# A change to a kernel

A Trainium2 kernel in raw Bass. Each change is traced through the code before it is run; then its result is given, and at the end why.

## The inputs

From the reference program:

~~~python
kernel_name = 'mk_gnn_preln_d2_gnn_r8_997d68'
~~~

The reference program's inputs, by name, type and shape:

~~~text
x: float32 [6250, 128]
src: int32 [100000]
dst: int32 [100000]
edge_attr_128: float32 [100000, 128]
L0_gnn_W1: float32 [2, 128, 128]
L0_gnn_b1: float32 [2, 128]
L0_gnn_gamma: float32 [2, 128]
L0_gnn_beta: float32 [2, 128]
L0_gnn_W2: float32 [2, 128, 128]
L0_gnn_b2: float32 [2, 128]
L1_gnn_w1a: float32 [128, 128]
L1_gnn_b1a: float32 [128]
L1_gnn_w1b: float32 [128, 128]
L1_gnn_b1b: float32 [128]
L1_gnn_eps1: float32 []
L1_gnn_w2a: float32 [128, 128]
L1_gnn_b2a: float32 [128]
L1_gnn_w2b: float32 [128, 128]
L1_gnn_b2b: float32 [128]
L1_gnn_eps2: float32 []
~~~

## The kernel

This version passes the check below. Parts that the changes do not touch are left out, as marked.

~~~python
from contextlib import ExitStack
from itertools import accumulate, groupby
from math import sqrt
import concourse.bass as bass
from concourse import mybir
ALU = mybir.AluOpType
ACT = mybir.ActivationFunctionType
AX_X = mybir.AxisListType.X
F32 = mybir.dt.float32
I32 = mybir.dt.int32
I16 = mybir.dt.int16
F16 = mybir.dt.float16
BF16 = mybir.dt.bfloat16
P = 128
NODES = 6250
EDGES = 100000
D = 128
EPP = 4
SUP = P * EPP
SUPERS = -(-EDGES // SUP)
TAIL_START = EDGES - SUP
OVERLAP = SUPERS * SUP - EDGES
SLOTS = 4
TURNS = SUPERS // SLOTS
HALVES = (range(0, 2), range(2, SLOTS))
WINDOWS = len(HALVES)
PAIRED = SUPERS // 2
WIN = 160
BLOCKS = -(-NODES // P)
PADDED = BLOCKS * P
ACC = PADDED + WIN
GB = 4
GROUPS = -(-BLOCKS // GB)
FIRST = P
SECOND = SUPERS - FIRST
LAST_BLOCK = NODES - (BLOCKS - 1) * P
SKIP = 34
COUNTED = SKIP * SLOTS
CHUNKS = COUNTED * EPP
CW = 30
CB = BLOCKS * CW
CBANKS = -(-CB // 512)
IOTA = CB + CB % 2
def unit_sizes():
    sizes, c = [], 0
    while c < CHUNKS:
        n = 1
        while n < 16 and c + n < CHUNKS:
            a, b = c * P / EDGES, (c + n + 1) * P / EDGES
            degree = EDGES / (NODES * (a + b))
            if NODES * (b * b - a * a) + 1 + 0.8 * sqrt((n + 1) * P) / degree > CW - 1:
                break
            n += 1
        sizes.append(n)
        c += n
    return sizes
UNIT_SIZES = unit_sizes()
UNITS = len(UNIT_SIZES)
UNIT_END = list(accumulate(UNIT_SIZES))
UNIT_OF = [k for k, n in enumerate(UNIT_SIZES) for _ in range(n)]
UNIT_RUNS = []
for n, same in groupby(range(UNITS), key=lambda k: UNIT_SIZES[k]):
    same = list(same)
    UNIT_RUNS.append((same[0], len(same), UNIT_END[same[0]] - n, n))
KEPT_TURNS = TURNS - SKIP
LEFT_PAIRS = KEPT_TURNS // 2
UPG = 17
KEPT = (LEFT_PAIRS + 1) * UPG
RING = 3
CELL_RING = 8
EDGE_TURNS = 2 * TURNS
LAYER_UNITS = [min(range(UNITS), key=lambda k: abs(2 * UNIT_END[k] - CHUNKS)) + 1, UNITS]
LAYER_CHUNKS = [0] + [UNIT_END[k - 1] for k in LAYER_UNITS]
COUNT_TURNS = TURNS - 2
def turn_chunks(n):
    layer, k = divmod(n, TURNS)
    c0, c1 = LAYER_CHUNKS[layer], LAYER_CHUNKS[layer + 1]
    at = [c0 + (c1 - c0) * min(max(t - 1, 0), COUNT_TURNS) // COUNT_TURNS for t in (k, k + 1)]
    return range(at[0], at[1])
def turn_units(n):
    return [UNIT_OF[c] for c in turn_chunks(n) if c + 1 in UNIT_END]
def hots(n):
    return sum(len(turn_chunks(t)) > 0 for t in range(n + 1))
MOST_CHUNKS = max(len(turn_chunks(n)) for n in range(EDGE_TURNS))
SPLIT = [(0, 13), (13, 25), (25, 37), (37, BLOCKS)]
HALF_B = SPLIT[1][1]
PARTS = 3
LN_EPS = 1e-5
BN_EPS = 1e-5
LAYERS = 4
assert SUPERS % SLOTS == 0 and OVERLAP % EPP == 0 and SECOND <= P
assert FIRST <= COUNTED < SUPERS and UNITS == KEPT and KEPT_TURNS % 2 == 1 and SKIP % 2 == 0
assert CBANKS == 3 and MOST_CHUNKS < CELL_RING and UPG * CW <= 512 and EPP * D == 512
def group_blocks(g):
    return range(g * GB, min((g + 1) * GB, BLOCKS))
def group_cols(g):
    return g * GB * P, len(group_blocks(g)) * P
def real_cols(g):
    c0, n = group_cols(g)
    return min(n, NODES - c0)
def gnn_kernel(nc, x, src, dst, edge_attr, W1, b1, gamma, beta, W2, b2,
               w1a, b1a, w1b, b1b, eps1, w2a, b2a, w2b, b2b, eps2, out):
    with ExitStack() as ctx:
        ctx.enter_context(nc.allow_non_contiguous_dma(reason="columns of biases"))
        def sb(name, shape, dt=F32):
            return ctx.enter_context(nc.sbuf_tensor(name, shape, dt))
        def sem(name):
            return ctx.enter_context(nc.semaphore(name))
        count_store = nc.dram_tensor("count_store", [KEPT, P, CB], F16, kind="Internal").ap()
        table = nc.dram_tensor("node_table", [PADDED, D], F32, kind="Internal").ap()
        ident = sb("ident", [P, P])
        iota_c = sb("iota_c", [P, IOTA], I16)
        round_off = sb("round_off", [P, BLOCKS])
        ones_row = sb("ones_row", [1, P])
        w_first = sb("w_first", [P, LAYERS, D])
        w_second = sb("w_second", [P, LAYERS, D])
        bias_first = sb("bias_first", [P, LAYERS])
# ... lines 118 to 147 left out
        cell_all = sb("cell_all", [P, CHUNKS])
        src_lo_all = sb("src_lo_all", [P, CHUNKS])
        rows_x = sb("rows_x", [P, BLOCKS, D])
        rows_h = sb("rows_h", [P, BLOCKS, D])
        acc = sb("acc", [P, ACC])
        hid_rows = hid[:, :].rearrange("p (b d) -> p b d", d=D)
        ln_tmp = sb("ln_tmp", [P, 3, BLOCKS])
        ln_neg_mean = sb("ln_neg_mean", [P, BLOCKS])
        ln_var = sb("ln_var", [P, BLOCKS])
        ln_rstd = sb("ln_rstd", [P, BLOCKS])
        bn_stats = sb("bn_stats", [P, GROUPS, 6])
        bn_mv = sb("bn_mv", [P, 2])
# ... lines 160 to 162 left out
        bn_tmp = sb("bn_tmp", [P, 1])
        idx = sb("idx", [P, 2, SLOTS, EPP], I32)
        xg = sb("xg", [P, 2, SLOTS, EPP, D])
        first_i = sb("first_i", [1, 2, WINDOWS], I32)
        hot = hid[:, 0:2 * SLOTS * EPP * WIN].rearrange("p (q u j w) -> p q u j w", q=2, u=SLOTS, j=EPP)
        late_hot = rows_h[:, :, :].rearrange("p b d -> p (b d)")[:, 0:2 * SLOTS * EPP * WIN].rearrange(
            "p (q c w) -> p q c w", q=2, w=WIN)
        cell_room = sb("cell_room", [P, max(UPG * HALF_B * CW, CELL_RING * CB)], F16)
        cells = cell_room[:, 0:CELL_RING * CB].rearrange("p (r c) -> p r c", c=CB)
        counts = [cell_room[:, 0:UPG * HALF_B * CW].rearrange("p (s c) -> p s c", s=UPG),
                  hid[:, :].bitcast(F16)[:, 0:UPG * (BLOCKS - HALF_B) * CW].rearrange("p (s c) -> p s c", s=UPG)]
        product = sb("product", [P, UPG, CW])
        count_out = sb("count_out", [P, 2, CB], F16)
        xp_room = sb("xp_room", [P, BLOCKS * PARTS * D], BF16)
        xp = xp_room[:, :].rearrange("p (b q d) -> p b q d", q=PARTS, d=D)
        w_rows = xp_room[:, 0:8 * D].bitcast(F32).rearrange("p (k d) -> p k d", d=D)
        src_hot = xp_room[:, 8 * D:(8 + 2 * MOST_CHUNKS) * D].bitcast(F16).rearrange("p (h j d) -> p h j d", h=2, d=D)
        LN0 = (8 + 2 * MOST_CHUNKS) * D
        ln_stats = xp_room[:, LN0:LN0 + 12 * BLOCKS].bitcast(F32).rearrange("p (b k) -> p b k", k=6)
        RING0 = LN0 + 5 * D
        ea = xp_room[:, RING0:RING0 + 2 * RING * SLOTS * EPP * D].bitcast(F32).rearrange(
            "p (t u j d) -> p t u j d", t=RING, u=SLOTS, j=EPP)
        psG = ctx.enter_context(nc.psum_tensor("psG", [P, 4, 512], F32))
        psA = ctx.enter_context(nc.psum_tensor("psA", [P, 4, 512], F32))
        ea_stage = psA[:, 3, 0:EPP * D]
        iota_bank = psG[:, 2:4, :].rearrange("p k c -> p (k c)").bitcast(I16)
        params_loaded = sem("params_loaded")
        x_loaded = [sem(f"x_loaded{g}") for g in range(GROUPS)]
        src_loaded = sem("src_loaded")
        dst_loaded = sem("dst_loaded")
        consts_made = sem("consts_made")
        pad_cleared = sem("pad_cleared")
        weights_turned = sem("weights_turned")
        weights_ready = sem("weights_ready")
        src_float = sem("src_float")
        src_cells = sem("src_cells")
        src_turned = sem("src_turned")
        src_ready = sem("src_ready")
        loc_float = sem("loc_float")
        loc_turned = sem("loc_turned")
        loc_ready = sem("loc_ready")
        stat_ready = sem("stat_ready")
        base_turned = sem("base_turned")
        unit_step = sem("unit_step")
        shift_ready = sem("shift_ready")
        flag_turned = sem("flag_turned")
        shift_turned = sem("shift_turned")
        flag_ready = sem("flag_ready")
        chunks_turned = sem("chunks_turned")
        cell_shift_ready = sem("cell_shift_ready")
        cell_shift_turned = sem("cell_shift_turned")
        rounds_ready = sem("rounds_ready")
# ... lines 215 to 245 left out
        ea_staged = sem("ea_staged")
# ... lines 247 to 254 left out
        windows_cleared = sem("windows_cleared")
        edges_added = sem("edges_added")
        src_hot_ready = sem("src_hot_ready")
        cells_ready = sem("cells_ready")
# ... lines 259 to 270 left out
        LG = GROUPS
        PARAMS = 16 * (2 * 6 + 4 + 3 + 1 + 2)
        CENTRED = (GROUPS - 4, GROUPS)
        LAG = 2
        NSPLIT = len(SPLIT)
        CHUNK_ROWS = ((0, FIRST), (1, COUNTED - FIRST))
        STAT_COLS = ((0, 0, 0, 3, 2, 0), (1, 0, 3, 1, 0, 256), (2, 1, 0, 1, 1, 256), (3, 1, 1, 3, 3, 0))
        CHUNK_COLS = (((0, 0), (3, 400)), ((2, 0), (3, 432)))
        def load_rounds(eng):
            eng.wait_ge(rounds_ready, 1)
            return eng.value_load(plan_i[0:1, 0:1], min_val=1, max_val=BLOCKS)
        def load_plan(eng):
            eng.wait_ge(plan_ready, 2)
            return (eng.value_load(plan_i[0:1, 1:2], min_val=0, max_val=SKIP),
                    eng.value_load(plan_i[0:1, 2:3], min_val=LEFT_PAIRS, max_val=TURNS // 2),
                    eng.value_load(plan_i[0:1, 3:4], min_val=0, max_val=1))
        def uses_before(layer, q, pairs):
            return (layer - 2) * (pairs + (1 - q))
        def groups_before(layer, pairs):
            return (layer - 2) * (pairs + 1)
        def pair_adds(rounds):
            return rounds * (2 * WINDOWS) + UPG
        def adds_before(layer, pairs, rounds):
            return (layer - 2) * (pairs * pair_adds(rounds) + rounds * WINDOWS + (2 * WINDOWS + UPG))
        block = ctx.enter_context(nc.Block())
        @block.sync
        def _(sp):
            def load_indices(arr, k, loaded):
                half = FIRST * SUP
                sp.dma_start(raw[:, k, :], arr[0:half].rearrange("(s e) -> s e", e=SUP)).then_inc(loaded, 16)
                sp.dma_start(raw[0:SECOND - 1, k + 1, :],
                             arr[half:half + (SECOND - 1) * SUP].rearrange("(s e) -> s e", e=SUP)).then_inc(loaded, 16)
                sp.dma_start(raw[SECOND - 1:SECOND, k + 1, :],
                             arr[TAIL_START:EDGES].rearrange("(s e) -> s e", s=1)).then_inc(loaded, 16)
            load_indices(src, 0, src_loaded)
            sp.wait_ge(pad_cleared, 1)
            for g in range(GROUPS):
# ... lines 308 to 311 left out
                else:
                    sp.dma_start(rows_x[0:LAST_BLOCK, b0, :], x[b0 * P:NODES, :]).then_inc(x_loaded[g], 16)
            load_indices(dst, 2, dst_loaded)
            for l in range(2):
# ... lines 316 to 328 left out
            def load_turn(n):
                k, t = n % TURNS, n % RING
                e0 = k * SLOTS * SUP
                most = SLOTS - 1
                sp.dma_start(ea[:, t, 0:most, :, :].rearrange("p u j d -> p u (j d)"),
                             edge_attr[e0:e0 + most * SUP, :].rearrange("(u p j) d -> p u (j d)", p=P, j=EPP)
                             ).then_inc(ea_loaded[t], 16)
                e1 = min(e0 + most * SUP, TAIL_START)
                sp.dma_start(ea[:, t, most, :, :].rearrange("p j d -> p (j d)"),
                             edge_attr[e1:e1 + SUP, :].rearrange("(p j) d -> p (j d)", j=EPP)
                             ).then_inc(ea_loaded[t], 16)
            def store_table(version):
                for g in range(GROUPS):
                    b0, nb = g * GB, len(group_blocks(g))
                    sp.wait_ge(rows_ready, version * LG + g + 1)
                    sp.dma_start(table_b[:, b0:b0 + nb, :], rows_h[:, b0:b0 + nb, :]).then_inc(table_written, 16)
            def edges(layer):
                for n in range(layer * TURNS, (layer + 1) * TURNS):
                    for k in turn_units(n):
                        sp.wait_ge(count_evicted, k + 1)
                        sp.dma_start(count_store[k], count_out[:, k % 2, :]).then_inc(count_stored[k % 2], 16)
                    if n + RING < EDGE_TURNS:
                        sp.wait_ge(scattered[n % 2], sp.snap(rounds * (n // 2 + 1) + 1))
                        load_turn(n + RING)
            def load_half(layer, k, h):
                group = 0 if isinstance(k, int) else sp.snap(k * use).with_bounds(min_val=0, max_val=LEFT_PAIRS)
                n = sp.snap(k + groups_before(layer, pairs) + 1)
                b = (slice(0, HALF_B * CW), slice(HALF_B * CW, CB))[h]
                sp.wait_ge(counts_used[h], n)
                sp.dma_start(counts[h][:, :, :],
                             count_store[bass.DynSlice(group * UPG, UPG), :, b].rearrange("s p c -> p s c")
                             ).then_inc(counts_loaded[h], 16)
            def load_counts(layer):
                sp.wait_ge(parts_ready, (layer - 1) * NSPLIT)
                load_half(layer, 0, 1)
                with sp.Fori(0, pairs) as k:
                    load_half(layer, k + 1, 0)
                    load_half(layer, k + 1, 1)
# ... lines 367 to 376 left out
            for h in range(2):
                sp.wait_ge(count_stored[h], 16 * len(range(h, UNITS, 2)))
            load_half(2, 0, 0)
            store_table(2)
# ... lines 381 to 384 left out
            for g in range(GROUPS):
# ... lines 386 to 390 left out
                else:
                    sp.dma_start(out[b0 * P:NODES, :], rows_h[0:LAST_BLOCK, b0, :]).then_inc(out_written, 16)
            sp.wait_ge(out_written, 16 * GROUPS)
        @block.gpsimd
        def _(pool):
            nc.gpsimd.memset(rows_x[:, BLOCKS - 1, :], 0.0).then_inc(pad_cleared, 1)
            nc.gpsimd.memset(acc[:, PADDED:ACC], 0.0).then_inc(consts_made, 1)
            nc.gpsimd.memset(small_eps[:, :], LN_EPS).then_inc(consts_made, 1)
            nc.gpsimd.memset(ident[:, :], 0.0).then_inc(consts_made, 1)
            pool.wait_ge(consts_made, 3)
            nc.gpsimd.affine_select(out=ident[:, :], in_=ident[:, :], compare_op=ALU.not_equal, fill=1.0,
                                    base=0, pattern=[[-1, P]], channel_multiplier=1).then_inc(consts_made, 1)
            nc.gpsimd.iota(iota_c[:, :], pattern=[[1, IOTA]], base=0, channel_multiplier=0).then_inc(more_consts, 1)
            nc.gpsimd.iota(round_off[:, :], pattern=[[WIN, BLOCKS]], base=0, channel_multiplier=0,
                           allow_small_or_imprecise_dtypes=True).then_inc(more_consts, 1)
            nc.gpsimd.memset(ones_row[:, :], 1.0).then_inc(more_consts, 1)
            pool.wait_ge(src_ready, 2)
            for layer in range(2):
                pool.wait_ge(table_written, 16 * GROUPS * (layer + 1))
                for n in range(layer * TURNS, (layer + 1) * TURNS):
                    for u in range(SLOTS):
                        h = u // len(HALVES[0])
                        if n >= 2 and u == HALVES[h][0]:
                            pool.wait_ge(summed, (n - 2) * SLOTS + HALVES[h][-1] + 1)
                        for j in range(EPP):
                            s = (n % TURNS) * SLOTS + u
# ... lines 417 to 422 left out
            for layer in range(2, LAYERS):
                pool.wait_ge(table_written, 16 * GROUPS * (layer + 1))
                def turn(k, q):
                    m = pool.snap(k + uses_before(layer, q, pairs))
                    pool.wait_ge(idx_ready[q], pool.snap(k + groups_before(layer, pairs) + 1))
                    pool.wait_ge(reduced[q], pool.snap(m * rounds + 1))
                    pool.sem_inc(slots_opened, 1)
                    for u in range(SLOTS):
                        for j in range(EPP):
                            nc.gpsimd.indirect_dma_start(
                                xg[:, q, u, j, :], None, table,
                                bass.IndirectOffsetOnAxis(ap=idx[:, q, u, j:j + 1], axis=0),
                            ).then_inc(row_gathered[q][u // len(HALVES[0])], 16)
                with pool.Fori(0, pairs) as k:
                    turn(k, 0)
# ... lines 438 to 440 left out
        def _(act):
            act.sem_inc(products_out, 1)
            for half in range(2):
                rows = (FIRST, SECOND)[half]
                act.wait_ge(src_turned, half + 1)
                act.copy(src_all[:, half * FIRST:half * FIRST + rows, :].rearrange("p s j -> p j s"),
                         psG[:, half, :].rearrange("p (j s) -> p j s", j=EPP)[:, :, 0:rows]).then_inc(src_ready, 1)
            def norm_rows(q, version):
                act.wait_ge(ln_var_ready, q + 1)
                act.activation(ln_rstd[:, :], ln_var[:, :], ACT.Sqrt, bias=small_eps[:, 0:1]).then_inc(ln_std_ready, 1)
                if version > 0:
                    act.wait_ge(table_written, 16 * LG * version)
                for g in range(CENTRED[q]):
                    for b in group_blocks(g):
                        last = act.activation(rows_h[:, b, :], rows_x[:, b, :], ACT.Relu, bias=ln_neg_mean[:, b:b + 1])
                    last.then_inc(centred, 1)
            def units_out(n):
                for k in turn_units(n):
                    act.wait_ge(cells_used, UNIT_END[k])
                    if k >= 2:
                        act.wait_ge(count_stored[k % 2], 16 * (k // 2))
                    act.copy(count_out[:, k % 2, :], psA[:, :, :].rearrange("p k c -> p (k c)")[:, 0:CB]
                             ).then_inc(count_evicted, 1)
            def stage_attributes(i):
                n, u = divmod(i, SLOTS)
                if u == 0:
                    act.wait_ge(ea_loaded[n % RING], 32 * (n // RING + 1))
                act.copy(ea_stage, ea[:, n % RING, u, :, :].rearrange("p j d -> p (j d)")).then_inc(ea_staged, 1)
            def edges(layer):
                act.wait_ge(cell_shift_ready, 1)
                stage_attributes(layer * TURNS * SLOTS)
                for n in range(layer * TURNS, (layer + 1) * TURNS):
                    t = n % RING
                    for slots in HALVES:
                        for u in slots:
                            i = n * SLOTS + u
                            act.wait_ge(summed, i + 1)
                            if i + 1 < (layer + 1) * TURNS * SLOTS:
                                stage_attributes(i + 1)
                        half = ea[:, t, slots[0]:slots[-1] + 1, :, :].rearrange("p u j d -> p (u j d)")
                        act.activation(half, half, ACT.Relu).then_inc(msg_ready, 1)
                        if slots == HALVES[0]:
                            units_out(n)
            def first_indices(layer):
                if layer == 2:
                    act.wait_ge(src_ready, 2)
                    act.copy(src_all[:, SUPERS:SUPERS + SLOTS, :],
                             src_all[:, bass.DynSlice((skipped * SLOTS), SLOTS), :]).then_inc(src_ready, 1)
                    act.wait_ge(src_ready, 3)
                for q in range(2):
                    s = act.snap((skipped + q) * SLOTS).with_bounds(min_val=0, max_val=SUPERS - SLOTS)
                    act.copy(idx[:, q, :, :], src_all[:, bass.DynSlice(s, SLOTS), :]).then_inc(idx_ready[q], 1)
            def counted_edges(layer):
                def next_indices(k, q):
                    landed = act.snap((k + uses_before(layer, q, pairs) + 1) * (16 * EPP * len(HALVES[0])))
                    for h in range(WINDOWS):
                        act.wait_ge(row_gathered[q][h], landed)
                    s = act.snap((2 * k + skipped + (q + 2)) * SLOTS).with_bounds(min_val=0, max_val=SUPERS)
                    act.copy(idx[:, q, :, :], src_all[:, bass.DynSlice(s, SLOTS), :]).then_inc(idx_ready[q], 1)
                def product_out(k, adds):
                    g = act.snap(k + groups_before(layer, pairs))
                    act.wait_ge(counts_used[1], act.snap(g + 2))
                    act.wait_ge(added, act.snap(adds + 1))
                    act.copy(product[:, :, :], psA[:, 0, 0:UPG * CW].rearrange("p (s c) -> p s c", s=UPG)
                             ).then_inc(products_out, 1)
                before = act.snap(adds_before(layer, pairs, rounds) + 0 * rounds)
                product_out(0, before)
                with act.Fori(0, pairs) as k:
                    next_indices(k, 0)
                    next_indices(k, 1)
                    product_out(k + 1, act.snap(k * pair_adds(rounds) + rounds * WINDOWS + UPG + before))
            def split_features(layer):
                for c in range(NSPLIT + 1):
                    if c < NSPLIT:
                        a, b = SPLIT[c]
                        act.wait_ge(rows_ready, (layer + 1) * LG)
                        act.activation(xp[:, a:b, 0, :], rows_h[:, a:b, :], ACT.Copy,
                                       scale=use_counts[:, 0:1]).then_inc(hi_ready, 1)
                    if c > 0:
                        a, b = SPLIT[c - 1]
                        act.wait_ge(rest_ready, (layer - 2) * NSPLIT + c)
                        act.copy(xp[:, a:b, 1, :], hid_rows[:, a:b, :]).then_inc(mid_ready, 1)
            def hidden(layer, g):
                c0, w = group_cols(g)
                act.wait_ge(first_done, layer * LG + g + 1)
                bank = g % 4 if layer != 2 else g % 2
                act.activation(hid[:, c0:c0 + w], psG[:, bank, 0:w], ACT.Identity if layer < 2 else ACT.Relu,
                               bias=bias_first[:, layer:layer + 1]).then_inc(hid_ready, 1)
            def second_out(layer, g):
                c0, w = group_cols(g)
                act.wait_ge(second_done, layer * LG + g + 1)
                act.activation(acc[:, c0:c0 + w], psA[:, g % 4, 0:w], ACT.Relu,
                               bias=bias_second[:, layer:layer + 1]).then_inc(next_ready, 1)
            def rows_out(layer, g):
                b0, nb = g * GB, len(group_blocks(g))
                if g == 0:
                    act.wait_ge(table_written, 16 * LG * (1, None, 3)[layer])
                act.wait_ge(rows_turned, layer * LG + g + 1)
                bank = g % 4 if layer != 2 else 2 + g % 2
                act.copy(rows_h[:, b0:b0 + nb, :], psG[:, bank, 0:nb * P].rearrange("p (b d) -> p b d", d=D)
                         ).then_inc(rows_ready, 1)
# ... lines 542 to 561 left out
            for g in range(GROUPS):
                c0, w = group_cols(g)
                act.wait_ge(cols_turned, g + 1)
                act.copy(acc[:, c0:c0 + w], psG[:, g % 4, 0:w]).then_inc(cols_ready, 1)
            act.wait_ge(weights_turned, 1)
            for k in range(4):
                dst_w = (w_first, w_second)[k % 2]
                act.copy(dst_w[:, 2 + k // 2, :], psG[:, 1, k * P:(k + 1) * P]).then_inc(weights_ready, 1)
            act.wait_ge(params_loaded, PARAMS)
            for layer in range(LAYERS):
# ... lines 572 to 584 left out
        def _(dve):
            steps = [0]
            def link(ins):
                steps[0] += 1
                ins.then_inc(vec, 1)
                dve.wait_ge(vec, steps[0])
# ... lines 591 to 595 left out
            def stats_of(g):
                for b in group_blocks(g):
                    last = nc.vector.bn_stats(ln_stats[:, b, :], rows_x[:, b, :])
                return last
            def norm_rows(q):
# ... lines 601 to 608 left out
                nc.vector.scalar_tensor_tensor(out=ln_var[:, :], in0=ln_tmp[:, 2, :], scalar=1.0 / D,
                                               in1=ln_var[:, :], op0=ALU.mult, op1=ALU.add).then_inc(ln_var_ready, 1)
                for g in range(CENTRED[q], GROUPS):
                    for b in group_blocks(g):
# ... lines 613 to 631 left out
            def window_add(window, first, width):
                cols = acc[:, bass.DynSlice(first, width)]
                return nc.vector.tensor_tensor(cols, cols, window, ALU.add)
            def set_iota():
                words = IOTA // 2
                link(nc.vector.tensor_scalar(iota_bank.bitcast(I32)[:, 0:words], iota_c.bitcast(I32)[:, 0:words], 0, None,
                                             ALU.bitwise_or))
            def clear_windows(layer):
                if layer == 0:
                    dve.wait_ge(weights_ready, 4)
                dve.wait_ge(rows_ready, (layer + 1) * LG)
                nc.vector.memset(psG[:, 0:2, :], 0.0).then_inc(windows_cleared, 1)
                nc.vector.memset(first_i[:, :, :], 0).then_inc(windows_cleared, 1)
                dve.wait_ge(windows_cleared, 2 * (layer + 1))
                set_iota()
            def add_windows(q, uses, adds):
                dve.wait_ge(scattered[q], dve.snap(uses + 1))
                dve.wait_ge(firsts_set[q], dve.snap(uses + 1))
                dve.sem_inc(windows_opened, 1)
                for h in range(WINDOWS):
                    first = dve.value_load(first_i[0:1, q, h:h + 1], min_val=0, max_val=NODES)
                    dve.wait_ge(window_added, dve.snap(adds + h + 1))
                    window_add(psG[:, q, h * WIN:(h + 1) * WIN], first, WIN).then_inc(window_added, 1)
            def edge_windows(layer, n):
                q, super0 = n % 2, (n % TURNS) * SLOTS
                pair0 = super0 // 2
                with dve.Fori(0, rounds) as r:
                    uses = dve.snap(rounds * (n // 2) + r)
                    adds = dve.snap((rounds * n + r) * WINDOWS + layer * 2 * WINDOWS)
                    add_windows(q, uses, adds)
                    nc.vector.tensor_scalar(first_i[:, q, :], pair_f[:, pair0:pair0 + WINDOWS],
                                            round_off[0:1, bass.DynSlice(r, 1)], float(NODES),
                                            ALU.add, ALU.min).then_inc(firsts_set[q], 1)
                    loc = loc_all[:, super0:super0 + SLOTS, :].rearrange("p s j -> p (s j)")
                    nc.vector.scalar_tensor_tensor(
                        out=hot[:, q, :, :, :].rearrange("p u j w -> p (u j) w"),
                        in0=loc.unsqueeze(2).broadcast_to((P, SLOTS * EPP, WIN)),
                        scalar=round_off[:, bass.DynSlice(r, 1)],
                        in1=iota_bank[:, 0:WIN].unsqueeze(1).broadcast_to((P, SLOTS * EPP, WIN)),
                        op0=ALU.subtract, op1=ALU.is_equal).then_inc(hot_set[q], 1)
            def count_cells(n):
                chunks = turn_chunks(n)
                if not chunks:
                    return
                slot = hots(n) % 2
                if n >= 2 and turn_chunks(n - 2):
                    dve.wait_ge(cells_used, turn_chunks(n - 2)[-1] + 1)
                elif n >= 3 and turn_chunks(n - 3):
                    dve.wait_ge(cells_used, turn_chunks(n - 3)[-1] + 1)
                nc.vector.tensor_tensor(
                    src_hot[:, slot, 0:len(chunks), :],
                    iota_bank[:, 0:P].unsqueeze(1).broadcast_to((P, len(chunks), P)),
                    src_lo_all[:, chunks[0]:chunks[-1] + 1].unsqueeze(2).broadcast_to((P, len(chunks), P)),
                    ALU.is_equal).then_inc(src_hot_ready, 1)
                for c in chunks:
                    if c >= CELL_RING:
                        dve.wait_ge(cells_used, c - CELL_RING + 1)
                    nc.vector.tensor_scalar(cells[:, c % CELL_RING, :], iota_bank[:, 0:CB], cell_all[:, c:c + 1], None,
                                            ALU.is_equal).then_inc(cells_ready, 1)
            def edges(layer):
                clear_windows(layer)
                for n in range(layer * TURNS, (layer + 1) * TURNS):
                    count_cells(n)
                    for u in range(SLOTS):
                        dve.wait_ge(ea_staged, n * SLOTS + u + 1)
                        dve.wait_ge(gathered[n % 2][u], 16 * EPP * (n // 2 + 1))
                        nc.vector.tensor_tensor(ea[:, n % RING, u, :, :].rearrange("p j d -> p (j d)"), ea_stage,
                                                xg[:, n % 2, u, :, :].rearrange("p j d -> p (j d)"),
                                                ALU.add).then_inc(summed, 1)
                    edge_windows(layer, n)
                end = (layer + 1) * TURNS
                for h, q in enumerate((end % 2, 1 - end % 2)):
                    turns = (end + 1 - q) // 2
                    add_windows(q, dve.snap(rounds * turns), dve.snap(rounds * (end * WINDOWS) + (2 * layer + h) * WINDOWS))
            def add_late_windows(q, uses, adds):
                dve.wait_ge(reduced[q], dve.snap(uses + 1))
                dve.wait_ge(firsts_ready[q], dve.snap(uses + 1))
                dve.sem_inc(windows_opened, 1)
                for h in range(WINDOWS):
                    first = dve.value_load(first_i[0:1, q, h:h + 1], min_val=0, max_val=NODES)
                    dve.wait_ge(added, dve.snap(adds + (h + 1)))
                    window_add(psG[:, q, h * WIN:(h + 1) * WIN], first, WIN).then_inc(added, 1)
            def late_windows(layer, k, q):
                m = dve.snap((k + uses_before(layer, q, pairs)) * rounds)
                a = dve.snap(k * pair_adds(rounds) + q * (rounds * WINDOWS + UPG) + adds_before(layer, pairs, rounds))
                super0 = dve.snap((2 * k + skipped + q) * SLOTS).with_bounds(min_val=0, max_val=SUPERS - SLOTS)
                pair0 = dve.snap((2 * k + skipped + q) * WINDOWS).with_bounds(min_val=0, max_val=PAIRED - WINDOWS)
                with dve.Fori(0, rounds) as r:
                    add_late_windows(q, dve.snap(m + r), dve.snap(r * WINDOWS + a))
                    nc.vector.tensor_scalar(first_i[:, q, :], pair_f[:, bass.DynSlice(pair0, WINDOWS)],
                                            round_off[0:1, bass.DynSlice(r, 1)], float(NODES),
                                            ALU.add, ALU.min).then_inc(firsts_ready[q], 1)
                    loc = loc_all[:, bass.DynSlice(super0, SLOTS), :].rearrange("p s j -> p (s j)")
                    nc.vector.scalar_tensor_tensor(
                        out=late_hot[:, q, :, :], in0=loc.unsqueeze(2).broadcast_to((P, SLOTS * EPP, WIN)),
                        scalar=round_off[:, bass.DynSlice(r, 1)],
                        in1=iota_bank[:, 0:WIN].unsqueeze(1).broadcast_to((P, SLOTS * EPP, WIN)),
                        op0=ALU.subtract, op1=ALU.is_equal).then_inc(hot_ready[q], 1)
            def add_units(layer, k, adds):
                group = dve.snap(k * use).with_bounds(min_val=0, max_val=LEFT_PAIRS)
                firsts = [dve.value_load(unit_i[0:1, bass.DynSlice(group * UPG + w, 1)],
                                         min_val=0, max_val=NODES) for w in range(UPG)]
                dve.wait_ge(products_out, dve.snap(k + (groups_before(layer, pairs) + 2)))
                for w, first in enumerate(firsts):
                    dve.wait_ge(added, dve.snap(adds + (w + 1)))
                    window_add(product[:, w, :], first, CW).then_inc(added, 1)
            def counted_edges(layer):
                dve.wait_ge(table_written, 16 * LG * (layer + 1))
                nc.vector.memset(psG[:, 0:2, :], 0.0).then_inc(windows_cleared, 1)
                nc.vector.memset(first_i[:, :, :], 0).then_inc(windows_cleared, 1)
                dve.wait_ge(windows_cleared, 2 * (layer + 1))
                set_iota()
                before = dve.snap(adds_before(layer, pairs, rounds) + 0 * rounds)
# ... lines 745 to 767 left out
            def mlp(layer):
# ... lines 769 to 805 left out
                else:
                    if layer == 2:
                        nc.vector.tensor_tensor(rows_x[:, :, :], rows_x[:, :, :],
                                                bias_last[:, :].unsqueeze(1).broadcast_to((P, BLOCKS, D)),
                                                ALU.add).then_inc(bias_added, 1)
                    behind = LAG + 1
                    for g in range(GROUPS + (behind if layer == 2 else 0)):
                        if g < GROUPS:
                            c0, w = group_cols(g)
                            dve.wait_ge(second_done, layer * LG + g + 1)
                            nc.vector.tensor_scalar(acc[:, c0:c0 + w], psA[:, g % 4, 0:w],
                                                    bias_second[:, layer:layer + 1], 0.0,
                                                    ALU.add, ALU.max).then_inc(next_ready, 1)
                        if layer == 2 and g >= behind:
                            c0, w = group_cols(g - behind)
# ... lines 821 to 830 left out
            for h, rows in halves:
# ... lines 832 to 840 left out
                nc.vector.tensor_tensor(st[:, 2:3], st[:, 1:2], st[:, 0:1], ALU.subtract).then_inc(stat_ready, 1)
                nc.vector.tensor_scalar(f, f, st[:, 0:1], None, ALU.subtract).then_inc(loc_float, 1)
            for h, rows in halves:
                dve.wait_ge(loc_turned, h + 1)
# ... lines 845 to 864 left out
            for k, m, j, nj, bank, at in STAT_COLS:
                nc.vector.tensor_copy(by_super[:, m, :, j:j + nj],
                                      psA[0:1, bank, at:at + nj * COUNTED].rearrange("o (j s) -> o s j", j=nj)
                                      ).then_inc(unit_step, 1)
            dve.wait_ge(unit_step, len(STAT_COLS))
            for k0, nk, c0, m in UNIT_RUNS:
                for k, op in ((0, ALU.min), (1, ALU.max)):
                    nc.vector.tensor_reduce(unit_f[:, k, k0:k0 + nk],
                                            chunk_f[:, k, c0:c0 + nk * m].rearrange("o (u c) -> o u c", c=m), AX_X, op
                                            ).then_inc(unit_step, 1)
            dve.wait_ge(unit_step, len(STAT_COLS) + 2 * len(UNIT_RUNS))
            for k0, nk, c0, m in UNIT_RUNS:
                nc.vector.tensor_copy(cell_shift_f[:, c0:c0 + nk * m].rearrange("o (u c) -> o u c", c=m),
                                      unit_f[:, 0, k0:k0 + nk].unsqueeze(2).broadcast_to((1, nk, m))).then_inc(unit_step, 1)
            nc.vector.tensor_copy(unit_i[:, :], unit_f[:, 0, :])
            nc.vector.tensor_tensor(unit_f[:, 2, :], unit_f[:, 1, :], unit_f[:, 0, :], ALU.subtract).then_inc(unit_step, 1)
            dve.wait_ge(unit_step, len(STAT_COLS) + 3 * len(UNIT_RUNS) + 1)
            nc.vector.tensor_tensor(cell_shift_f.rearrange("o (s j) -> o s j", j=EPP),
                                    base_f[:, 0:COUNTED].unsqueeze(2).broadcast_to((1, COUNTED, EPP)),
                                    cell_shift_f.rearrange("o (s j) -> o s j", j=EPP), ALU.subtract).then_inc(cell_shift_ready, 1)
            link(nc.vector.tensor_reduce(plan_f[:, 2:3], unit_f[:, 2, :], AX_X, ALU.max))
            nc.vector.tensor_scalar(plan_f[:, 3:4], plan_f[:, 2:3], float(CW), None, ALU.is_lt).then_inc(flag_ready, 1)
            dve.wait_ge(flag_ready, 1)
            nc.vector.tensor_copy(plan_i[:, 3:4], plan_f[:, 3:4])
            nc.vector.tensor_scalar(plan_i[:, 1:2], plan_f[:, 3:4], float(SKIP), None, ALU.mult).then_inc(plan_ready, 1)
            nc.vector.tensor_scalar(plan_i[:, 2:3], plan_f[:, 3:4], -float(SKIP // 2), float(TURNS // 2), ALU.mult,
                                    ALU.add).then_inc(plan_ready, 1)
            dve.wait_ge(flag_turned, 1)
            nc.vector.tensor_copy(use_counts[:, :], psA[:, 2, 0:1]).then_inc(flag_ready, 1)
            dve.wait_ge(chunks_turned, 2)
            for h, rows in CHUNK_ROWS:
                bank, at = CHUNK_COLS[0][h]
                nc.vector.tensor_copy(src_c[:, h * FIRST:h * FIRST + rows, :].rearrange("p s j -> p j s"),
                                      psG[:, bank, at:at + EPP * rows].rearrange("p (j s) -> p j s", j=EPP)).then_inc(src_cells, 1)
            dve.wait_ge(src_cells, 2)
            nc.vector.tensor_scalar(src_hi, src_c, P.bit_length() - 1, None, ALU.arith_shift_right).then_inc(src_cells, 1)
            nc.vector.tensor_scalar(src_c, src_c, P - 1, None, ALU.bitwise_and).then_inc(src_cells, 1)
            dve.wait_ge(src_cells, 4)
            nc.vector.tensor_copy(src_lo_all[:, :].rearrange("p (s j) -> p s j", j=EPP), src_c)
            for h, rows in CHUNK_ROWS:
                bank, at = CHUNK_COLS[1][h]
                part = slice(h * FIRST, h * FIRST + rows)
                nc.vector.scalar_tensor_tensor(
                    out=cell_all[:, :].rearrange("p (s j) -> p j s", j=EPP)[:, :, part],
                    in0=src_hi.rearrange("p s j -> p j s")[:, :, part], scalar=float(CW),
                    in1=psG[:, bank, at:at + EPP * rows].rearrange("p (j s) -> p j s", j=EPP),
                    op0=ALU.mult, op1=ALU.add).then_inc(src_cells, 1)
            dve.wait_ge(src_cells, 6)
            dve.wait_ge(cell_shift_turned, 2)
            for bank in range(2):
                part = slice(bank * 512, min(CHUNKS, (bank + 1) * 512))
                nc.vector.tensor_tensor(cell_all[:, part], cell_all[:, part], psA[:, bank, 0:part.stop - part.start],
                                        ALU.add).then_inc(src_cells, 1)
            dve.wait_ge(src_cells, 8)
            dve.wait_ge(shift_turned, 1)
# ... lines 920 to 932 left out
            for layer in range(LAYERS):
# ... lines 934 to 936 left out
                elif layer == 1:
                    dve.wait_ge(next_ready, 1 * LG)
                else:
                    dve.wait_ge(acc_scaled, LG)
                if layer < 2:
                    edges(layer)
                else:
                    split_features(layer)
                    counted_edges(layer)
# ... lines 946 to 949 left out
        def _(pe):
            for q in range(2):
                pe.sem_inc(scattered[q], 1)
                pe.sem_inc(reduced[q], 1)
            for h in range(2):
                pe.sem_inc(counts_used[h], 1)
            pe.wait_ge(consts_made, 4)
            def turn_indices(tables, ready, bank0, done):
                for h, rows in ((0, FIRST), (1, SECOND)):
                    pe.wait_ge(ready, h + 1)
                    for j in range(EPP):
                        last = nc.tensor.transpose(psG[:, bank0 + h, j * P:j * P + rows],
                                                   flt[0:rows, tables + h, j::EPP], ident[0:rows, 0:rows])
                    last.then_inc(done, 1)
            turn_indices(0, src_float, 0, src_turned)
            pe.wait_ge(src_ready, 2)
            def turn_rows(q):
                for g in range(GROUPS):
                    pe.wait_ge(rows_ready, (0, 2)[q] * LG + g + 1)
                    if g >= 4:
                        pe.wait_ge(cols_ready, q * LG + g - 3)
                    for k, b in enumerate(group_blocks(g)):
                        last = nc.tensor.transpose(psG[:, g % 4, k * P:(k + 1) * P], rows_h[:, b, :], ident[:, :])
                    last.then_inc(cols_turned, 1)
            def build_counts(n):
                chunks = turn_chunks(n)
                for i, c in enumerate(chunks):
                    k = UNIT_OF[c]
                    first, end = UNIT_END[k] - UNIT_SIZES[k], UNIT_END[k]
                    if i == 0:
                        pe.wait_ge(src_hot_ready, hots(n))
                    if c == first and k > 0:
                        pe.wait_ge(count_evicted, k)
                    pe.wait_ge(cells_ready, c + 1)
                    for bank in range(CBANKS):
                        c0 = bank * 512
                        w = min(512, CB - c0)
                        last = nc.tensor.matmul(psA[:, bank, 0:w], src_hot[:, hots(n) % 2, i, :],
                                                cells[:, c % CELL_RING, c0:c0 + w], start=(c == first), stop=(c == end - 1))
                    last.then_inc(cells_used, 1)
            def edge_windows(layer, n):
                q, t = n % 2, n % RING
                pe.wait_ge(msg_ready, (n + 1) * WINDOWS)
                with pe.Fori(0, rounds) as r:
                    pe.wait_ge(hot_set[q], pe.snap(rounds * (n // 2) + r + 1))
                    pe.wait_ge(window_added, pe.snap((rounds * n + r) * WINDOWS + (layer * 2 * WINDOWS + WINDOWS + 1)))
                    for h, slots in enumerate(HALVES):
                        for u in slots:
                            for j in range(EPP):
                                last = nc.tensor.matmul(
                                    psG[:, q, h * WIN:(h + 1) * WIN], ea[:, t, u, j, :], hot[:, q, u, j, :],
                                    start=(u == slots[0] and j == 0), stop=(u == slots[-1] and j == EPP - 1))
                    last.then_inc(scattered[q], 1)
            def edges(layer):
                for n in range(layer * TURNS, (layer + 1) * TURNS):
                    build_counts(n)
                    edge_windows(layer, n)
            def multiply_counts(layer, k, h):
                out_cols = psA[:, 0, 0:UPG * CW].rearrange("p (s c) -> p s c", s=UPG)
                g = pe.snap(k + groups_before(layer, pairs) + 1)
                if h == 0:
                    pe.wait_ge(products_out, g)
                pe.wait_ge(parts_ready, (layer - 2) * NSPLIT + (2, NSPLIT)[h])
                pe.wait_ge(counts_loaded[h], pe.snap(g * 16))
                blocks = (range(0, HALF_B), range(HALF_B, BLOCKS))[h]
                for i, b in enumerate(blocks):
                    for part in range(PARTS):
                        last = nc.tensor.matmul(out_cols, xp[:, b, part, :], counts[h][:, :, i * CW:(i + 1) * CW],
                                                start=(b == 0 and part == 0), stop=(b == BLOCKS - 1 and part == PARTS - 1))
                last.then_inc(counts_used[h], 1)
            def late_windows(layer, k, q):
                uses = pe.snap(k + uses_before(layer, q, pairs))
                landed = pe.snap((uses + 1) * (16 * EPP * len(HALVES[0])))
                m = pe.snap(uses * rounds + 1)
                with pe.Fori(0, rounds) as r:
                    pe.wait_ge(hot_ready[q], pe.snap(m + r))
                    for h, slots in enumerate(HALVES):
                        pe.wait_ge(row_gathered[q][h], landed)
                        for u in slots:
                            for j in range(EPP):
                                last = nc.tensor.matmul(
                                    psG[:, q, h * WIN:(h + 1) * WIN], xg[:, q, u, j, :], late_hot[:, q, u * EPP + j, :],
                                    start=(u == slots[0] and j == 0), stop=(u == slots[-1] and j == EPP - 1))
                    last.then_inc(reduced[q], 1)
            def counted_edges(layer):
                multiply_counts(layer, 0, 0)
                multiply_counts(layer, 0, 1)
                late_windows(layer, 0, 0)
                with pe.Fori(0, pairs) as k:
                    multiply_counts(layer, k + 1, 0)
                    late_windows(layer, k, 1)
                    multiply_counts(layer, k + 1, 1)
                    late_windows(layer, k + 1, 0)
# ... lines 1043 to 1070 left out
            def first_product(layer, g, bank, banks):
                c0, w = group_cols(g)
                if g >= banks:
                    pe.wait_ge(hid_ready, layer * LG + g - banks + 1)
                nc.tensor.matmul(psG[:, bank, 0:w], w_first[:, layer, :], acc[:, c0:c0 + w],
                                 start=True, stop=True).then_inc(first_done, 1)
            def second_product(layer, g):
                c0, w = group_cols(g)
                pe.wait_ge(act_ready if layer < 2 else hid_ready, layer * LG + g + 1)
                if g >= 4:
                    pe.wait_ge(next_ready, layer * LG + g - 3)
                nc.tensor.matmul(psA[:, g % 4, 0:w], w_second[:, layer, :], hid[:, c0:c0 + w],
                                 start=True, stop=True).then_inc(second_done, 1)
            def last_product(layer, g):
                pe.wait_ge(hid_ready, layer * LG + g + 1)
                if g >= 4:
                    pe.wait_ge(rows_ready, LAYERS * LG + g - 3)
                for k, b in enumerate(group_blocks(g)):
                    last = nc.tensor.matmul(psA[:, g % 4, k * P:(k + 1) * P], hid[:, b * P:(b + 1) * P],
                                            w_second[:, layer, :], start=True, stop=True)
                last.then_inc(second_done, 1)
            def to_rows(layer, g, bank, banks):
                pe.wait_ge(next_ready, layer * LG + g + 1)
                if g >= banks:
                    pe.wait_ge(resid_ready if layer == 1 else rows_ready, {0: 1, 1: 0, 2: 3}[layer] * LG + g - banks + 1)
                else:
                    pe.wait_ge(hid_ready, (layer + 1) * LG if layer < 2 else layer * LG + g + 1)
                for k, b in enumerate(group_blocks(g)):
                    last = nc.tensor.transpose(psG[:, bank, k * P:(k + 1) * P], acc[:, b * P:(b + 1) * P], ident[:, :])
                last.then_inc(rows_turned, 1)
# ... lines 1101 to 1126 left out
            for k in range(2):
# ... lines 1128 to 1132 left out
                last.then_inc(chunks_turned, 1)
            pe.wait_ge(cell_shift_ready, 1)
            for bank in range(2):
                part = slice(bank * 512, min(CHUNKS, (bank + 1) * 512))
                nc.tensor.matmul(psA[:, bank, 0:part.stop - part.start], ones_row[0:1, :], cell_shift_f[0:1, part],
                                 start=True, stop=True).then_inc(cell_shift_turned, 1)
            pe.wait_ge(flag_ready, 1)
            nc.tensor.matmul(psA[:, 2, 0:1], ones_row[0:1, :], plan_f[0:1, 3:4], start=True, stop=True).then_inc(flag_turned, 1)
            pe.wait_ge(weights_ready, 4)
            rounds = load_rounds(pe)
# ... lines 1143 to 1152 left out
_INS = ['x', 'src', 'dst', 'edge_attr_128', 'L0_gnn_W1', 'L0_gnn_b1', 'L0_gnn_gamma', 'L0_gnn_beta', 'L0_gnn_W2',
        'L0_gnn_b2', 'L1_gnn_w1a', 'L1_gnn_b1a', 'L1_gnn_w1b', 'L1_gnn_b1b', 'L1_gnn_eps1', 'L1_gnn_w2a',
        'L1_gnn_b2a', 'L1_gnn_w2b', 'L1_gnn_b2b', 'L1_gnn_eps2']
def kernel(**inputs):
# ... lines 1157 to 1162 left out
    for name in _INS:
        a = _np.ascontiguousarray(_np.atleast_1d(_np.asarray(inputs[name])))
        arrays[f"in_{name}_dram"] = a
        args.append(nc.dram_tensor(f"in_{name}_dram", a.shape, _mybir.dt.from_np(a.dtype), kind="ExternalInput").ap())
    out = nc.dram_tensor("out_dram", (NODES, D), F32, kind="ExternalOutput").ap()
# ... lines 1168 to 1171 left out
~~~

## The check

Each version is built for the chip and then run in the instruction-level simulator with its race detector on. The run must end, and the outputs must be finite and agree with the reference within bounds. A version can fail by a data race, a semaphore race, a deadlock, NaN or inf, wrong values, a read of memory that it has not written, or a refusal by the build. The simulator fills memory that was never written with NaN and refuses most reads of bytes that still belong to an earlier tile.

## Change 1, to the kernel above

~~~diff
--- before.py
+++ after.py
@@ -37,10 +37,10 @@
 SKIP = 34
 COUNTED = SKIP * SLOTS
 CHUNKS = COUNTED * EPP
-CW = 30
+CW = 40
 CB = BLOCKS * CW
 CBANKS = -(-CB // 512)
-IOTA = CB + CB % 2
+IOTA = CB // 2
 def unit_sizes():
     sizes, c = [], 0
     while c < CHUNKS:
@@ -48,7 +48,7 @@
         while n < 16 and c + n < CHUNKS:
             a, b = c * P / EDGES, (c + n + 1) * P / EDGES
             degree = EDGES / (NODES * (a + b))
-            if NODES * (b * b - a * a) + 1 + 0.8 * sqrt((n + 1) * P) / degree > CW - 1:
+            if NODES * (b * b - a * a) + 1 + 0.9 * sqrt((n + 1) * P) / degree > CW - 1:
                 break
             n += 1
         sizes.append(n)
@@ -64,10 +64,10 @@
     UNIT_RUNS.append((same[0], len(same), UNIT_END[same[0]] - n, n))
 KEPT_TURNS = TURNS - SKIP
 LEFT_PAIRS = KEPT_TURNS // 2
-UPG = 17
+UPG = 12
 KEPT = (LEFT_PAIRS + 1) * UPG
 RING = 3
-CELL_RING = 8
+CELL_RING = 6
 EDGE_TURNS = 2 * TURNS
 LAYER_UNITS = [min(range(UNITS), key=lambda k: abs(2 * UNIT_END[k] - CHUNKS)) + 1, UNITS]
 LAYER_CHUNKS = [0] + [UNIT_END[k - 1] for k in LAYER_UNITS]
@@ -90,7 +90,8 @@
 LAYERS = 4
 assert SUPERS % SLOTS == 0 and OVERLAP % EPP == 0 and SECOND <= P
 assert FIRST <= COUNTED < SUPERS and UNITS == KEPT and KEPT_TURNS % 2 == 1 and SKIP % 2 == 0
-assert CBANKS == 3 and MOST_CHUNKS < CELL_RING and UPG * CW <= 512 and EPP * D == 512
+assert CB % 2 == 0 and IOTA <= 1024 and MOST_CHUNKS <= CELL_RING and EPP * D == 512
+assert CBANKS == 4 and UPG * CW <= 512 and HALF_B * UPG >= CELL_RING * BLOCKS // 2
 def group_blocks(g):
     return range(g * GB, min((g + 1) * GB, BLOCKS))
 def group_cols(g):
@@ -184,8 +185,8 @@
             "p (t u j d) -> p t u j d", t=RING, u=SLOTS, j=EPP)
         psG = ctx.enter_context(nc.psum_tensor("psG", [P, 4, 512], F32))
         psA = ctx.enter_context(nc.psum_tensor("psA", [P, 4, 512], F32))
-        ea_stage = psA[:, 3, 0:EPP * D]
-        iota_bank = psG[:, 2:4, :].rearrange("p k c -> p (k c)").bitcast(I16)
+        iota_bank = psG[:, 2, :].bitcast(I16)
+        ea_stage = psG[:, 3, 0:EPP * D]
         params_loaded = sem("params_loaded")
         x_loaded = [sem(f"x_loaded{g}") for g in range(GROUPS)]
         src_loaded = sem("src_loaded")
@@ -479,8 +480,7 @@
                                 stage_attributes(i + 1)
                         half = ea[:, t, slots[0]:slots[-1] + 1, :, :].rearrange("p u j d -> p (u j d)")
                         act.activation(half, half, ACT.Relu).then_inc(msg_ready, 1)
-                        if slots == HALVES[0]:
-                            units_out(n)
+                    units_out(n)
             def first_indices(layer):
                 if layer == 2:
                     act.wait_ge(src_ready, 2)
@@ -686,8 +686,10 @@
                 for c in chunks:
                     if c >= CELL_RING:
                         dve.wait_ge(cells_used, c - CELL_RING + 1)
-                    nc.vector.tensor_scalar(cells[:, c % CELL_RING, :], iota_bank[:, 0:CB], cell_all[:, c:c + 1], None,
-                                            ALU.is_equal).then_inc(cells_ready, 1)
+                    for h in range(2):
+                        nc.vector.tensor_scalar(cells[:, c % CELL_RING, h * IOTA:(h + 1) * IOTA], iota_bank[:, 0:IOTA],
+                                                float(h * IOTA), cell_all[:, c:c + 1], ALU.add, ALU.is_equal
+                                                ).then_inc(cells_ready, 1)
             def edges(layer):
                 clear_windows(layer)
                 for n in range(layer * TURNS, (layer + 1) * TURNS):
@@ -971,16 +973,19 @@
                     for k, b in enumerate(group_blocks(g)):
                         last = nc.tensor.transpose(psG[:, g % 4, k * P:(k + 1) * P], rows_h[:, b, :], ident[:, :])
                     last.then_inc(cols_turned, 1)
-            def build_counts(n):
+            def build_counts(n, part):
                 chunks = turn_chunks(n)
-                for i, c in enumerate(chunks):
+                ends = [i for i, c in enumerate(chunks) if c + 1 in UNIT_END]
+                cut = ends[0] + 1 if ends else len(chunks)
+                for i in (range(cut), range(cut, len(chunks)))[part]:
+                    c = chunks[i]
                     k = UNIT_OF[c]
                     first, end = UNIT_END[k] - UNIT_SIZES[k], UNIT_END[k]
                     if i == 0:
                         pe.wait_ge(src_hot_ready, hots(n))
                     if c == first and k > 0:
                         pe.wait_ge(count_evicted, k)
-                    pe.wait_ge(cells_ready, c + 1)
+                    pe.wait_ge(cells_ready, 2 * (c + 1))
                     for bank in range(CBANKS):
                         c0 = bank * 512
                         w = min(512, CB - c0)
@@ -1002,8 +1007,9 @@
                     last.then_inc(scattered[q], 1)
             def edges(layer):
                 for n in range(layer * TURNS, (layer + 1) * TURNS):
-                    build_counts(n)
+                    build_counts(n, 0)
                     edge_windows(layer, n)
+                    build_counts(n, 1)
             def multiply_counts(layer, k, h):
                 out_cols = psA[:, 0, 0:UPG * CW].rearrange("p (s c) -> p s c", s=UPG)
                 g = pe.snap(k + groups_before(layer, pairs) + 1)
~~~

### Trace

1. Hunks in order.
   - a: `CW` 40, so `CB` is 49*40 = 1960, `CBANKS` 4, `IOTA` 980.
   - b: unit limit factor 0.9.
   - c: `UPG` 12, `CELL_RING` 6.
   - d: asserts rewritten.
   - e: `iota_bank` becomes psG bank 2 only; `ea_stage` moves from psA bank 3 to psG bank 3.
   - f: ACT's `units_out(n)` runs after both halves.
   - g: each cell row is made by two DVE instructions, so `cells_ready` rises by 2 per chunk.
   - h: PE's `build_counts` is split around `edge_windows`, with a wait of `2 * (c + 1)`.

2. Build asserts. SUPERS is 196, TURNS 49, CHUNKS 544, KEPT_TURNS 15, LEFT_PAIRS 7, KEPT 8*12 = 96. A unit of m chunks at c is allowed when (2c+m)*0.00128*(8m + 0.636*sqrt(m)) <= 38.
   - Size 16 holds up to c = 105: seven units end at 112.
   - Then 15, 13, 12, 11, 10, 10, 9, 9, 8, 8, 8 end at 225 (18 units).
   - Five 7s end at 260 (23), seven 6s at 302 (30), eleven 5s at 357 (41), twenty-two 4s at 445 (63), thirty-three 3s at 544 (96).

   UNITS equals KEPT. A unit ends at 272, so each layer has 272 chunks over 47 turns, 5 or 6 per turn; MOST_CHUNKS is 6 <= 6. `HALF_B * UPG` is 300 >= 147, `UPG * CW` is 480 <= 512, and `IOTA` 980 <= 1024. All hold.

3. Space. `cell_room` is max(12*25*40, 6*1960) = 12000 fp16 against 12750 before. `count_out` grows by 1960 bytes per partition, `iota_c` shrinks by 980, and `product` shrinks slightly. The hid-backed half of `counts` is 12*24*40 = 11520 fp16, within 12544. There is no net growth.

4. Cells arithmetic. h=0 compares iota 0..979 with the cell; h=1 adds 980.0 and compares, covering 980..1959. These are exact small integers. The input is int16 read from PSUM and the output fp16 in SBUF; only one tensor input is in PSUM. `set_iota` writes 490 int32 words, so 980 int16 are defined. The other readers use 160 and 128. Closed by `words = IOTA // 2`.

5. `cells_ready` counts. Chunk c contributes increments 2c+1 and 2c+2 from DVE, which is in order; PE waits for 2(c+1). Slot reuse: chunk c waits `cells_used` >= c-5, so chunk c-6 is finished. Each count matches.

6. Does the split order deadlock? Turn 1 holds chunks 0..4, all in unit 0: cut is 5, and part 1 is empty. For a later turn with two unit ends, part 0 stops after the first end. PE then does `edge_windows(n)`, which needs `msg_ready` 2(n+1); ACT gives both before `units_out(n)`. ACT then waits `cells_used` for the first unit, already produced, evicts it, and PE's part 1 passes `pe.wait_ge(count_evicted, k)`. DVE, in turn n+1, may wait in `count_cells` for chunks of turn n's part 1; PE needs from DVE only turn n's `hot_set` and window adds, which precede. SP waits on `count_evicted` before loading turn n+3, and turns n+1 and n+2 are already requested. On turn 48 the same order holds. No cycle.

7. psA bank 3 as a count bank. Its earlier content, STAT_COLS with bank 3, is read by DVE before DVE makes any cells, so `cells_ready` orders the first count matmul. ACT's `units_out` reads 1960 columns after `cells_used`, and the next unit waits `count_evicted`. Bank 3 is covered like the other three.

8. psG bank 3 as staging during the steady loop. ACT writes it, DVE reads it in the `summed` add, and ACT waits `summed` i+1 before the next copy. DVE's iota is in bank 2 and PE's windows in banks 0 and 1, so bank-level separation holds. At layer 1, bank 3's earlier reader is ACT's own `rows_out(0, g)`, `psG[:, g % 4]`, after `rows_turned`.

9. psG bank 3 at layer 0's first staging. Who used the bank before, and what orders ACT after it? `CHUNK_COLS = (((0, 0), (3, 400)), ((2, 0), (3, 432)))` places transposed chunk data in psG bank 3: COUNTED-FIRST is 8 rows, times EPP 4, so columns 400..431 and 432..463. PE writes them (body partly unprinted, ending in `chunks_turned`). DVE reads them in the `src_c` copies, then in the `cell_all` scalar_tensor_tensor, whose `in1=psG[:, bank, at:at + EPP * rows]`.
   ACT's first staging is guarded by
   `act.wait_ge(cell_shift_ready, 1)` and `act.wait_ge(ea_loaded[0], 32)`,
   then writes columns 0..511 of psG bank 3.

10. Where does `cell_shift_ready` rise? On the subtract over `cell_shift_f`, which comes before `link(... plan_f[:, 2:3] ...)`, before the plan writes, before `dve.wait_ge(flag_turned, 1)`, and before `dve.wait_ge(chunks_turned, 2)`. Every DVE read of the `CHUNK_COLS` data in psG bank 3 therefore comes after the signal that ACT waits on. The wait suited the old place: the psA bank 3 STAT_COLS reads end before it. For the new place it says nothing. PE's chunk transposes need not be complete at that signal either.

11. Could another wait close this? ACT's printed earlier waits are on `src_turned`, `cols_turned`, `weights_turned` and `params_loaded`. The first two and the weights concern other data, and none follows the DVE reads of `CHUNK_COLS`. The data-dependent `summed` wait comes only after the first copy. ACT's lines 572 to 584 and SP's lines before the first `load_turn` are left out; a wait on `src_cells` there would close it, but none is printed, and an explicit `cell_shift_ready` wait inside `edges` would then have been redundant. `ea` lies past `w_rows`, `src_hot` and `ln_stats`, so the printed aliases give its early load no reason to wait for the chunk reads.

12. Consequence. ACT writing bank 3 and DVE reading bank 3, the same bytes 400..463, are unordered. The Trainium skill's PSUM page says that ScalarE against VectorE on one bank and quadrant collides, with no arbitration. In timing, DVE still has several plan instructions plus a PE round trip (`flag_turned`) before its reads, so an ACT copy right after the signal would also overwrite the chunk data and spoil cells for supers 128..135.

13. Weighing. The asserts, unit count, rings, split order and semaphore arithmetic close. The fault left is the staging bank move, with a guard that precedes the bank's last readers. It is met in setup of layer 0, before any result, and the race detector would report it before values could be compared. The left-out ACT lines are the remaining doubt. The forecast is a data race on psG bank 3.

Verdict before the run: it fails with a data race (chance of passing: 17 in 100).

### Result

The version failed with a data race.

~~~text
PsumBankConflict: PSUM bank conflict (core 0): Activation WRITE(psG) and the earlier PE WRITE(psG) both use PSUM bank 3, partitions 0-31, and nothing orders them: the earlier instruction is PE instruction #106 and engine Activation is only synchronized with PE instructions through #89.
Prior Instruction I-20061 :  PE Matmult out=[dt.float32@psG_set+1992:[[2048, 128], [1, 8]]] in=[dt.float32@ident_set:[[128, 8], [1, 8]], dt.float32@hid_set+3968:[[6272, 8], [1, 128]]] start_tensor_calc=True stop_tensor_calc=True is_transpose=True tile_size=(32, 128) tile_position=(0, 0)  update:S[chunks_turned]++1
Current Instruction I-6395 : ACT TensorCopy wait:S[ea_loaded0]>=32 out=[dt.float32@psG_set+1536:[[2048, 128], [1, 512]]] in=[dt.float32@xp_room_set+1600:[[9408, 128], [1, 512]]]  update:S[ea_staged]++1
~~~

## Trying a fix

Steps 9 to 12 found it. `Activation WRITE(psG)` is the first `ea_stage` copy; PE #106 is the last chunk transpose, updating `chunks_turned`. ACT knows PE only through #89. A repair needs a signal after DVE's reads of setup data; `windows_cleared` follows all of them.

~~~diff
--- before.py
+++ after.py
@@ -469,5 +469,5 @@
                 act.copy(ea_stage, ea[:, n % RING, u, :, :].rearrange("p j d -> p (j d)")).then_inc(ea_staged, 1)
             def edges(layer):
-                act.wait_ge(cell_shift_ready, 1)
+                act.wait_ge(windows_cleared, 2 * (layer + 1))
                 stage_attributes(layer * TURNS * SLOTS)
                 for n in range(layer * TURNS, (layer + 1) * TURNS):
~~~

DVE clears the windows after waiting `chunks_turned` and after its setup reads, so ACT's copy follows both PE and DVE on psG bank 3. The risk is a cycle: DVE first waits for `weights_ready` and `rows_ready`, but ACT supplies its share before `edges`, and layer 1's gathers already need those rows. `windows_cleared` rises only on DVE, in order. A second fault in the count split or bank changes could still surface, though the arithmetic closes. Chance of passing: 83 in 100.

The patched version passed the check.

The run confirms that the simulator finds no fault left with the patch; it was not run on a chip. The patch cures the fault, since ACT's staging now follows DVE's setup reads and hence PE's transposes. It adds some order, because the first copy of each of layers 0 and 1 also waits for the window clears, giving up that overlap. The forecast's "ACT supplies its share before `edges`" rests partly on left-out calls. No other printed place needs mending.

## Why change 1 failed

The rule is that an engine that takes over a bank must be ordered after the other engines' last earlier accesses there; a signal that need not follow those accesses does not order them. DVE raises `cell_shift_ready` before its `dve.wait_ge(chunks_turned, 2)`, so ACT's wait on it does not cover PE's chunk transposes into psG bank 3. The Trainium skill's PSUM page says that two engines accessing one bank and quadrant at once raise `PSUM_COLLISION` without arbitration. In the earlier kernel the stage was psA bank 3, whose `STAT_COLS` reads precede `cell_shift_ready`, and that protected it. A copy that ran between the transposes and DVE's reads would also overwrite the chunk columns; this was not run on a chip.

The trace in hindsight. Steps 9 and 10 decided it. Step 10's closing sentence names the reported pair, PE's transposes; step 12 dwells on the DVE reads, which no message shows. Step 12's "bytes 400..463" is a slip: they are fp32 columns of the bank, as step 9 has them.

Step 11 is incomplete where it says "ACT's printed earlier waits are on `src_turned`, `cols_turned`, `weights_turned` and `params_loaded`": the printed `norm_rows` also has `act.wait_ge(ln_var_ready, q + 1)`, its call unprinted. Step 11 left a doubt over left-out ACT lines; the failing run settles that no wait there ordered ACT after the chunk transposes.

Step 6's "PE needs from DVE only turn n's `hot_set` and window adds" leaves out `src_hot_ready` and `cells_ready`, on which `build_counts` waits. DVE raises both in `count_cells(n)`, before it enters turn n+1, so the conclusion of step 6 stands.

The unit counts of step 2 sum to 96, and the pass of the patched version supports the split order and the counts of `cells_ready` in the simulator.

To carry over. When a buffer moves to another PSUM bank, recheck its first guard against the new bank's last writers and readers, since a semaphore that covered the old bank need not follow the new bank's earlier users.
